# A change to a kernel

A Trainium2 kernel in raw Bass. Each change is traced through the code before it is run; then its result is given, and at the end why.

## The inputs

From the reference program:

~~~python
kernel_name = 'mk_prb_d1_jaxref_r4_4d471f'
_drawn_inputs = setup_inputs
def setup_inputs(seed: int=0):
    np.random.seed(seed)
    _w = jnp.asarray
    def _L0_attn_setup():
        import jax, jax.numpy as jnp
        import numpy as np
        B, T, D, N, R = (2, 512, 256, 16, 64)
        key = jax.random.key(seed)
        ks = jax.random.split(key, 8)
        sc = 0.02
        return {'x': jax.random.normal(ks[0], (B, T, D), jnp.float32), 'W_in': jax.random.normal(ks[1], (2 * D, D), jnp.float32) * sc, 'conv_w': jax.random.normal(ks[2], (D, 3), jnp.float32) * sc, 'W_x': jax.random.normal(ks[3], (R + 2 * N, D), jnp.float32) * sc, 'W_dt': jax.random.normal(ks[4], (D, R), jnp.float32) * sc, 'b_dt': jnp.ones((D,), jnp.float32), 'A_log': jnp.full((D, N), -2.0, jnp.float32), 'D_param': jnp.ones((D,), jnp.float32), 'W_C': jax.random.normal(ks[5], (D, N), jnp.float32) * sc, 'W_out': jax.random.normal(ks[6], (D, D), jnp.float32) * sc}
    _L0_attn_in = _L0_attn_setup()
    def _L0_ffn_setup():
        import jax, jax.numpy as jnp
        import numpy as np
        B, C, D = (2, 512, 256)
        I = 512
        E, K = (8, 2)
        CF = 1.25
        key = jax.random.key(seed)
        k1, k2, k3, k4 = jax.random.split(key, 4)
        scale = 0.02
        return {'hidden_states': jax.random.normal(k1, (B, C, D), jnp.float32), 'Wg': jax.random.normal(k2, (E, D), jnp.float32) * scale, 'W1': jax.random.normal(k3, (E, D, 2 * I), jnp.float32) * scale, 'W2': jax.random.normal(k4, (E, I, D), jnp.float32) * scale}
    _L0_ffn_in = _L0_ffn_setup()
    _d = {'L0_attn_x': _L0_attn_in['x'], 'L0_attn_W_in': _L0_attn_in['W_in'], 'L0_attn_conv_w': _L0_attn_in['conv_w'], 'L0_attn_W_x': _L0_attn_in['W_x'], 'L0_attn_W_dt': _L0_attn_in['W_dt'], 'L0_attn_b_dt': _L0_attn_in['b_dt'], 'L0_attn_A_log': _L0_attn_in['A_log'], 'L0_attn_D_param': _L0_attn_in['D_param'], 'L0_attn_W_C': _L0_attn_in['W_C'], 'L0_attn_W_out': _L0_attn_in['W_out'], 'L0_ffn_Wg': _L0_ffn_in['Wg'], 'L0_ffn_W1': _L0_ffn_in['W1'], 'L0_ffn_W2': _L0_ffn_in['W2']}
    _x0 = _d['L0_attn_x']
    _d['L0_attn_x'] = jax.random.normal(jax.random.fold_in(jax.random.key(seed), 1), (1, 4096, 256), dtype=_x0.dtype)
    del _x0
    return _d
def setup_inputs(seed=0):
    import zlib
    import numpy as np
    out = dict(_drawn_inputs(seed))
    spreads = {'L0_attn_b_dt': (1.0, 0.6), 'L0_attn_A_log': (-2.0, 0.6), 'L0_attn_D_param': (1.0, 0.6)}
    factors = {'L0_attn_W_in': 8.0,
     'L0_attn_conv_w': 8.0,
     'L0_attn_W_x': 8.0,
     'L0_attn_W_C': 8.0,
     'L0_attn_W_out': 8.0,
     'L0_ffn_Wg': 29.056,
     'L0_ffn_W1': 25.376,
     'L0_ffn_W2': 25.32}
    for name, (base, spread) in spreads.items():
        noise = np.random.default_rng([zlib.crc32(name.encode()), seed]).standard_normal(out[name].shape)
        drawn = base * np.exp(spread * noise) if base else spread * noise
        out[name] = jnp.asarray(drawn.astype(out[name].dtype))
    for name, factor in factors.items():
        out[name] = (out[name] * factor).astype(out[name].dtype)
    return out
~~~

## The kernel

This version passes the check below. Parts that the changes do not touch are left out, as marked.

~~~python
import concourse.bass as bass
from concourse import mybir
from contextlib import ExitStack
P = 128
T, D, NS, R = 4096, 256, 16, 64
NE, F, CAP = 8, 512, 1280
TC = 512
NCH, TPC, KD = T // TC, TC // P, D // P
QT = 256
NQ, NA = CAP // QT, F // P
NU = KD * NS
EPS = 1e-5
RC = R + NS
CW, CB, CA, CD, CEND = 0, 6, 8, 40, 42
OUT_OF_BOUNDS = 16384
DX = D + 2
def build(nc, x, w_in, w_out, w_x, w_dtc, wg, par, w1, w2, out):
    f32, f32r, bf16 = mybir.dt.float32, mybir.dt.float32r, mybir.dt.bfloat16
    i32, u32 = mybir.dt.int32, mybir.dt.uint32
    ALU, ACT, AX = mybir.AluOpType, mybir.ActivationFunctionType, mybir.AxisListType.X
    table_in = nc.dram_tensor("expert_in", [NE * CAP, DX], f32, kind="Internal").ap()
    table_out = nc.dram_tensor("expert_out", [2 * T, D], f32, kind="Internal").ap()
    ctx = ExitStack()
    with ctx:
        def sb(name, shape, dt=f32):
            return ctx.enter_context(nc.sbuf_tensor(name, shape, dt))
        def sem(name):
            return ctx.enter_context(nc.semaphore(name))
        ident = sb("ident", [P, P])
        identb = sb("identb", [P, P], bf16)
        before = sb("before", [P, P], bf16)
# ... lines 32 to 58 left out
        rstd = sb("rstd", [P, TPC])
        lg = sb("lg", [P, TPC, NE])
        lg2 = sb("lg2", [P, TPC, NE])
        eq = sb("eq", [P, TPC, NE])
        top = sb("top", [P, TPC, 2])
        code = sb("code", [P, TPC, 2])
        hot = sb("hot", [P, TPC, 2, NE])
        hotb = sb("hotb", [P, TPC, NE], bf16)
        base = sb("base", [P, NE])
        pos = sb("pos", [P, TPC, NE])
        hotpos = sb("hotpos", [P, TPC, 2, NE])
        slot = sb("slot", [P, TPC, 2])
        over = sb("over", [P, TPC, 2])
# ... lines 72 to 80 left out
        sp = sb("sp", [P, TC])
        bsplit = sb("bsplit", [P, TPC, 3 * NS], bf16)
        brest = sb("brest", [P, TPC, NS])
        bT = sb("bT", [3 * NS, TC], bf16)
        drive = sb("drive", [P, 4, TC])
        carry = sb("carry", [P, NU])
        hsum = sb("hsum", [P, TC])
        xres = w_in_sb[:, :, :].rearrange("p k (j d) -> p (k j) d", d=D)
        w1_raw = sb("w1_raw", [P, KD, 2 * F])
        w1_hi = sb("w1_hi", [P, KD, 2 * F], f32r)
        w1_lo = sb("w1_lo", [P, KD, 2 * F], f32r)
        w2_sb = sb("w2_sb", [P, NA, D])
        xe = [sb(f"xe{b}", [P, QT // P, DX]) for b in range(2)]
        xe_hi = sb("xe_hi", [P, KD, QT], f32r)
        xe_lo = sb("xe_lo", [P, KD, QT], f32r)
        hh = [sb(f"hh{b}", [P, NA, QT]) for b in range(3)]
        eo = [sb(f"eo{b}", [P, QT // P, D]) for b in range(2)]
        second = sb("second", [P, QT // P])
        oidx = [sb(f"oidx{q}", [P, QT // P], i32) for q in range(NQ)]
        ps = ctx.enter_context(nc.psum_tensor("ps", [P, 8, 512], f32))
        ps_t = ps[:, 0:2, :]
        ps_x = ps[:, 2:4, :]
        ps_z = ps[:, 4:6, :].rearrange("p b (j d) -> p (b j) d", d=D)
        ps_l = ps[:, 6, 0:TPC * NE].rearrange("p (j e) -> p j e", e=NE)
        ps_r = ps[:, 7, 0:TPC * NE].rearrange("p (j e) -> p j e", e=NE)
        ps_c = ps[:, 7, TPC * NE:(TPC + 1) * NE]
        ps_h = ps[:, 0:4, :].rearrange("p a (g t) -> p a g t", t=QT)
        ps_b = ps[:, 4:6, :]
        m0 = ps[:, 6, :]
        m1 = ps[:, 7, :]
        m0b = m0.bitcast(bf16)
        names = """settled v_sum v_tag v_xin const_ready d_w d_par zero_done zero_out
            var_ready sd_ready xn_ready t_done xnT_ready xc_done xc_kept lg_done hot_ready z_done z_kept
            pos_done idx_ready rows_sent v_self a_self g_self
            pe_t pe_bc pe_s1 pe_s2 pe_dt pe_c pe_xd pe_b pe_bt pe_op
            a_hi a_whi a_dt_read a_abs a_ex a_lg a_c a_proj a_bt a_exp a_gelu a_eo a_xs a_z a_aneg a_gate
            v_lo v_wlo v_dt v_drive v_scan v_conv v_conv_step v_bs v_bs_step v_h v_op v_aneg v_oidx v_total v_gate
            g_u g_group g_step g_y g_y_step g_x
            d_raw d_w2 d_xr""".split()
        S = {n: sem(n) for n in names}
        d_xin = [sem(f"d_xin{h}") for h in range(2)]
        d_scatter = [sem(f"d_scatter{h}") for h in range(2)]
        d_xe = [sem(f"d_xe{b}") for b in range(2)]
        d_send = [sem(f"d_send{b}") for b in range(2)]
        d_rows = [sem(f"d_rows{h}") for h in range(2)]
        d_out = [sem(f"d_out{h}") for h in range(2)]
        def wait(eng, name, value):
            if isinstance(value, int) and value <= 0:
                return
            eng.wait_ge(S[name] if isinstance(name, str) else name, value)
        def sends(it, q):
            return q % 2, (it * 3 + q // 2) if q % 2 == 0 else (it * 2 + q // 2)
        def settle(eng):
            eng.sem_inc(S["settled"], 1)
        def x_rows(c, n=TPC):
            return x[bass.ds(c * TC, n * P), :].rearrange("(j p) d -> p j d", p=P)
        block = ctx.enter_context(nc.Block())
        @block.sync
        def _(sp_):
            e = sp_
            def load_x(c, h):
                e.dma_start(xin[h], x_rows(c)).then_inc(d_xin[h], 16)
            load_x(0, 0)
            load_x(1, 1)
# ... lines 145 to 148 left out
                for h in range(2):
                    e.wait_ge(S["xn_ready"], i * 2 + (h + 1))
                    load_x(i * 2 + (h + 2), h)
            e.dma_start(w_x_sb[:, :, :], w_x).then_inc(S["d_w"], 16)
            e.dma_start(w_out_sb[:, :, :], w_out).then_inc(S["d_w"], 16)
            e.dma_start(w_dtc_sb[:, :], w_dtc).then_inc(S["d_w"], 16)
            def load_w1(i):
                e.dma_start(w1_raw[:, :, :], w1[bass.ds(i * P, P), :].rearrange("p (k f) -> p k f", k=KD)).then_inc(S["d_raw"], 16)
            def load_w2(i):
                e.dma_start(w2_sb[:, :, :], w2[bass.ds(i * P, P), :].rearrange("p (a d) -> p a d", a=NA)).then_inc(S["d_w2"], 16)
            def load_xe(i, q):
                src = table_in[bass.ds(i * CAP + q * QT, QT), :].rearrange("(j p) d -> p j d", p=P)
                e.dma_start(xe[q % 2][:, :, :], src).then_inc(d_xe[q % 2], 16)
            load_w1(0)
            load_w2(0)
            wait(e, "rows_sent", 2 + NCH)
            load_xe(0, 0)
            def step(it, first, last):
                if not last:
                    wait(e, "v_wlo", it * NA + NA)
                    load_w1(it + 1)
                if not first:
                    wait(e, "g_x", it)
                    e.dma_start(xres, x_rows(it - 1)).then_inc(S["d_xr"], 16)
                for q in range(NQ):
                    if q < NQ - 1:
                        wait(e, "pe_t", it * NQ + (q if q else -1))
                        wait(e, "v_oidx", it * NQ + (q if q else -1))
                        load_xe(it, q + 1)
                    elif not last:
                        wait(e, "pe_t", it * NQ + NQ)
                        wait(e, "v_oidx", it * NQ + NQ)
                        load_xe(it + 1, 0)
                    if q == 1 and not first:
                        wait(e, "pe_s2", it * NQ)
                        load_w2(it)
            step(0, True, False)
            with e.Fori(1, NCH - 1) as it:
                step(it, False, False)
            step(NCH - 1, False, True)
            wait(e, "g_x", NCH)
            e.dma_start(xres, x_rows(NCH - 1)).then_inc(S["d_xr"], 16)
            for b in range(2):
                e.wait_ge(d_send[b], 32 * SENDS[b])
            wait(e, "g_y", 2 * NCH)
            wait(e, "v_scan", NCH * NU)
            with e.Fori(0, NCH // 2) as i:
                for h in range(2):
                    c = i * 2 + h
                    e.wait_ge(S["v_total"], c + 1)
                    for k in range(2):
                        src = table_out[bass.ds(c * TC + k * T, TC), :].rearrange("(j p) d -> p j d", p=P)
                        e.dma_start(rows[:, h, :, k, :], src).then_inc(d_rows[h], 16)
        @block.gpsimd
        def _(g):
            cnt = [0]
            def inc(ins):
                cnt[0] += 1
                ins.then_inc(S["const_ready"], 1)
            inc(g.memset(zeros, 0.0))
            inc(g.memset(yy[:, :, :], 0.0))
            inc(g.memset(ident[:, :], 0.0))
            inc(g.memset(before[:, :], 1.0))
            inc(g.memset(onesb[:, :], 1.0))
# ... lines 213 to 217 left out
            inc(g.iota(tag[:, :], pattern=[[P, T // P]], base=-OUT_OF_BOUNDS, channel_multiplier=1,
                       allow_small_or_imprecise_dtypes=True))
            inc(g.iota(desc[:, :, :], pattern=[[0, TPC], [-1, NE]], base=NE, channel_multiplier=0,
                       allow_small_or_imprecise_dtypes=True))
            wait(g, "const_ready", cnt[0])
            inc(g.affine_select(out=ident[:, :], in_=ident[:, :], compare_op=ALU.not_equal, fill=1.0,
                                base=0, pattern=[[-1, P]], channel_multiplier=1))
            inc(g.affine_select(out=before[:, :], in_=before[:, :], compare_op=ALU.is_gt, fill=0.0,
# ... lines 226 to 233 left out
            g.sem_inc(S["g_x"], 1)
# ... lines 235 to 248 left out
            def drive_job(J, m):
                wait(g, "v_dt", J + 1)
                wait(g, "g_y", J - 1)
                g.tensor_tensor(uu[:, m, :], dt[:, m, :], xs[:, m, :], ALU.mult).then_inc(S["g_u"], 1)
                g.tensor_scalar(dx[:, m, :], xs[:, m, :], par_sb[:, CD + m:CD + m + 1], 0.0, ALU.mult, ALU.add).then_inc(S["g_u"], 1)
            def group(it, G):
                b, m = G % 2, G // 4
# ... lines 256 to 261 left out
                if G % 4 == 0:
                    wait(g, "g_y", it * 2 + m)
                    g.tensor_tensor(hsum[:, :], state[:, b, 0, :], state[:, b, 1, :], ALU.add).then_inc(S["g_group"], 1)
                    group.n += 2
                else:
                    g.tensor_tensor(state[:, b, 0, :], state[:, b, 0, :], state[:, b, 1, :], ALU.add).then_inc(S["g_step"], 1)
                    wait(g, "g_step", it * G_STEPS + group.n + 3)
# ... lines 269 to 271 left out
            def y_job(it, m):
                J = it * 2 + m
                wait(g, "g_group", it * 8 + 4 * (m + 1))
                wait(g, "a_c", J + 1)
                wait(g, "pe_op", it * 2)
                g.tensor_tensor(hsum[:, :], hsum[:, :], cc[:, m, :], ALU.mult).then_inc(S["g_y_step"], 1)
                wait(g, "g_y_step", J + 1)
                g.tensor_tensor(yy[:, m, :], hsum[:, :], dx[:, m, :], ALU.add).then_inc(S["g_y"], 1)
            def add_x(c):
                wait(g, "v_op", c * 2 + 2)
                wait(g, "d_xr", (c + 1) * 16)
                zc = z[:, bass.ds(c * TPC, TPC), :]
                g.tensor_tensor(zc, zc, xres, ALU.add).then_inc(S["g_x"], 1)
            def send(it, q):
                b, before_ = sends(it, q)
                wait(g, "a_eo", it * NQ + (q + 1))
                wait(g, "v_oidx", it * NQ + (q + 1))
                settle(g)
                for j in range(QT // P):
                    g.indirect_dma_start(table_out, bass.IndirectOffsetOnAxis(ap=oidx[q][:, j:j + 1].bitcast(u32), axis=0),
                                         eo[b][:, j, :], None, bounds_check=2 * T - 1, oob_is_err=False).then_inc(d_send[b], 16)
            drive_job(0, 0)
            def step(it, first, last):
                group.n = 0
                drive_job(it * 2 + 1, 1)
                for G in range(8):
                    if G in (0, 1) and not first:
                        send(it - 1, 3 + G)
                    if G == 3:
                        if first:
                            wait(g, "zero_out", 16 * ZERO_OUT_DMAS)
                        send(it, 0)
                    group(it, G)
                    if G == 3:
                        y_job(it, 0)
                    if G == 4 and not first:
                        add_x(it - 1)
                    if G == 4:
                        send(it, 1)
                    if G == 5 and not last:
                        drive_job(it * 2 + 2, 0)
                    if G == 6:
                        send(it, 2)
                y_job(it, 1)
                assert group.n == G_STEPS
# ... lines 317 to 324 left out
        def _(a):
# ... lines 326 to 332 left out
            def deviation(c):
                a.wait_ge(S["var_ready"], c + 1)
                a.activation(sd[:, :], mv[:, :, 1], ACT.Sqrt).then_inc(S["sd_ready"], 1)
            def keep_xnT(c, h):
                a.wait_ge(S["t_done"], c + 1)
                a.wait_ge(S["z_done"], c + 1)
                a.activation(xnT[h], ps_t, ACT.Copy).then_inc(S["xnT_ready"], 1)
            def keep_xc(c):
                a.wait_ge(S["xc_done"], c + 1)
                a.activation(xc[:, :, bass.ds(c * TC + 1, TC)], ps_x, ACT.Copy).then_inc(S["xc_kept"], 1)
# ... lines 343 to 356 left out
            def split_w(i, q4, part):
                if q4 is not None:
                    wait(a, "pe_s1", q4 + part + 1)
                if part == 0:
                    wait(a, "d_raw", i * 16 + 16)
                dst = w1_hi[:, :, :].rearrange("p k (g f) -> p k g f", g=2)[:, :, :, part * P:(part + 1) * P]
                src = w1_raw[:, :, :].rearrange("p k (g f) -> p k g f", g=2)[:, :, :, part * P:(part + 1) * P]
                for k in range(KD):
                    a.activation(dst[:, k], src[:, k], ACT.Copy).then_inc(S["a_whi"], 1)
            def dt_job(J, m):
                b = par_sb[:, CB + m:CB + m + 1]
                wait(a, "pe_dt", J + 1)
                wait(a, "v_dt", J)
                wait(a, "g_u", 2 * J - 2)
                a.activation(sp[:, :], m0, ACT.Abs, bias=b).then_inc(S["a_abs"], 1)
                a.activation(dt[:, m, :], m0, ACT.Relu, bias=b).then_inc(S["a_dt_read"], 1)
                wait(a, "a_abs", J + 1)
                a.activation(sp[:, :], sp[:, :], ACT.Exp, scale=-1.0).then_inc(S["a_ex"], 1)
                wait(a, "a_ex", J + 1)
                a.activation(sp[:, :], sp[:, :], ACT.Ln, bias=1.0).then_inc(S["a_lg"], 1)
            def c_job(J, m):
                wait(a, "pe_c", J + 1)
                wait(a, "g_y", J - 1)
                a.activation(cc[:, m, :], m0, ACT.Copy).then_inc(S["a_c"], 1)
            def silu_xs(c):
                wait(a, "v_conv", c * 2 + 2)
                a.activation(xs[:, :, :], xs[:, :, :], ACT.Silu).then_inc(S["a_xs"], 1)
            def proj_out(c):
                wait(a, "pe_xd", c + 1)
                a.activation(proj[:, :], m0[0:RC, :], ACT.Copy).then_inc(S["a_proj"], 1)
            def bt_out(c):
                wait(a, "pe_bt", c + 1)
                a.activation(bT[:, :], m0b[0:3 * NS, 0:TC], ACT.Copy).then_inc(S["a_bt"], 1)
            a.wait_ge(S["idx_ready"], NCH)
            a.activation(gap[:, :], gap[:, :], ACT.Exp).then_inc(S["a_gate"], 1)
            silu_xs(0)
            for part in range(NA):
                split_w(0, None, part)
            proj_out(0)
# ... lines 396 to 400 left out
            def high(it, q):
                wait(a, "pe_t", it * NQ + (q + 1))
                a.activation(xe_hi[:, :, :], m0.rearrange("p (k t) -> p k t", t=QT), ACT.Copy).then_inc(S["a_hi"], 1)
            def exps(it, n):
                for _ in range(min(n, NU - exps.u)):
                    u = exps.u
                    exps.u += 1
                    if u % NS == 0:
                        wait(a, "v_dt", it * 2 + (u // NS + 1))
                    wait(a, "v_scan", it * NU + (u - 7))
                    a.activation(decay[:, u % 8, :], dt[:, u // NS, :], ACT.Exp, scale=a_neg[:, u:u + 1]).then_inc(S["a_exp"], 1)
            def eo_out(it, q):
                b, uses = sends(it, q)
                wait(a, "pe_s2", it * NQ + (q + 1))
                wait(a, d_send[b], uses * 32)
                a.activation(eo[b][:, :, :], m1.rearrange("p (j d) -> p j d", d=D), ACT.Copy).then_inc(S["a_eo"], 1)
            high(0, 0)
            def step(it, first, last):
                exps.u = 0
                exps(it, 4)
                for q in range(NQ):
                    if q >= 2:
                        eo_out(it, q - 2)
                    elif not first:
                        eo_out(it - 1, q + 3)
                    if q == 0:
                        dt_job(it * 2 + 1, 1)
                    if q == 2 and not last:
                        proj_out(it + 1)
                    exps(it, 2)
                    if q == 0:
                        c_job(it * 2 + 1, 1)
                    if q == 3 and not last:
                        dt_job(it * 2 + 2, 0)
                        c_job(it * 2 + 2, 0)
                    exps(it, 2 if q else 1)
                    if q == 1:
                        zc = z[:, bass.ds(it * TPC, TPC), :]
                        if not last:
                            silu_xs(it + 1)
                        a.activation(zc, zc, ACT.Silu).then_inc(S["a_z"], 1)
                    wait(a, "pe_s1", it * (NQ * NA) + NA * (q + 1))
                    wait(a, "pe_s2", it * NQ + (q - 1))
                    a.activation(hh[HB[q]][:, :, :], ps_h[:, :, 0, :], ACT.Gelu).then_inc(S["a_gelu"], 1)
                    if q < NQ - 1:
                        high(it, q + 1)
                    elif not last:
                        high(it + 1, 0)
                        for part in range(NA):
                            split_w(it + 1, it * (NQ * NA) + 4 * NA, part)
                    exps(it, 3 if q < 2 else 2)
                exps(it, NU)
                if not last:
                    bt_out(it + 1)
            step(0, True, False)
            with a.Fori(1, NCH - 1) as it:
# ... lines 457 to 469 left out
        def _(v):
            def statistics(c, h, n):
                v.wait_ge(d_xin[h], n * 16 + 16)
                for j in range(TPC):
                    v.bn_stats(stats[:, j, :], xin[h][:, j, :]).then_inc(S["v_self"], 1)
                v.wait_ge(S["v_self"], c * V0 + TPC)
                settle(v)
                for j in range(TPC):
                    v.bn_aggr(mv[:, j, :], stats[:, j, :]).then_inc(S["v_self"], 1)
                v.wait_ge(S["v_self"], c * V0 + 2 * TPC)
                v.tensor_scalar(mv[:, :, 1], mv[:, :, 1], EPS, None, ALU.add).then_inc(S["var_ready"], 1)
            def normalise(c, h):
                v.wait_ge(S["sd_ready"], c + 1)
                v.reciprocal(rstd[:, :], sd[:, :]).then_inc(S["v_self"], 1)
                v.wait_ge(S["v_self"], c * V0 + 2 * TPC + 1)
                v.wait_ge(S["rows_sent"], c + 1)
                for j in range(TPC):
                    last = v.tensor_scalar(xn[h][:, j, 0:D], xin[h][:, j, :], mv[:, j, 0:1], rstd[:, j:j + 1],
                                           ALU.subtract, ALU.mult)
                last.then_inc(S["xn_ready"], 1)
            def route(c, h):
                n = [0]
                def link(ins):
                    n[0] += 1
                    ins.then_inc(S["g_self"], 1)
                    v.wait_ge(S["g_self"], c * VR + n[0])
                def bc(ap):
                    return ap.unsqueeze(2).to_broadcast([P, TPC, NE])
# ... lines 498 to 519 left out
                v.scalar_tensor_tensor(sidx[h][:, :].rearrange("p (j k) -> p j k", k=2), code[:, :, :], -float(CAP), tmp2[:, :, :],
                                       ALU.mult, ALU.add).then_inc(S["idx_ready"], 1)
                v.wait_ge(S["z_done"], c + 3)
                v.tensor_copy(z[:, bass.ds(c * TPC, TPC), :], ps_z).then_inc(S["z_kept"], 1)
# ... lines 524 to 538 left out
            def conv(c):
# ... lines 540 to 542 left out
                for tap in range(3):
                    for m in range(KD):
                        src = xc[:, m, bass.ds(c * TC + tap, TC)]
                        w = par_sb[:, CW + 3 * m + tap:CW + 3 * m + tap + 1]
                        if tap == 0:
                            v.tensor_scalar(xs[:, m, :], src, w, None, ALU.mult).then_inc(S["v_conv_step"], 1)
                        else:
                            v.wait_ge(S["v_conv_step"], n + (2 * (tap - 1) + m + 1))
                            v.scalar_tensor_tensor(xs[:, m, :], src, w, xs[:, m, :], ALU.mult, ALU.add)\
                             .then_inc(S["v_conv_step" if tap == 1 else "v_conv"], 1)
            def b_split(c):
                src = m0[:, 0:TPC * NS].rearrange("p (j n) -> p j n", n=NS)
                hi, mid, lo = (bsplit[:, :, r * NS:(r + 1) * NS] for r in range(3))
                wait(v, "pe_b", c + 1)
                v.tensor_copy(hi, src).then_inc(S["v_bs_step"], 1)
                v.wait_ge(S["v_bs_step"], c * 3 + 1)
                v.tensor_tensor(brest[:, :, :], src, hi, ALU.subtract).then_inc(S["v_bs_step"], 1)
                v.wait_ge(S["v_bs_step"], c * 3 + 2)
                v.tensor_copy(mid, brest[:, :, :]).then_inc(S["v_bs_step"], 1)
                v.wait_ge(S["v_bs_step"], c * 3 + 3)
                v.tensor_tensor(lo, brest[:, :, :], mid, ALU.subtract).then_inc(S["v_bs"], 1)
            def dt_out(J, m):
                wait(v, "a_lg", J + 1)
                v.scalar_tensor_tensor(dt[:, m, :], dt[:, m, :], 1e-5, sp[:, :], ALU.add, ALU.add).then_inc(S["v_dt"], 1)
            def split_w(i, part):
                wait(v, "a_whi", i * (2 * NA) + 2 * (part + 1))
                for k in range(KD):
                    dst, raw, hi = (t[:, :, :].rearrange("p k (g f) -> p k g f", g=2)[:, k, :, part * P:(part + 1) * P]
                                    for t in (w1_lo, w1_raw, w1_hi))
                    last = v.tensor_tensor(dst, raw, hi, ALU.subtract)
                last.then_inc(S["v_wlo"], 1)
            conv(0)
            wait(v, "a_aneg", 1)
            v.tensor_scalar(a_neg[:, :], a_neg[:, :], -1.0, None, ALU.mult).then_inc(S["v_aneg"], 1)
            wait(v, "a_gate", 1)
            v.tensor_scalar(gate[:, :, 0], gap[:, :], 1.0, None, ALU.add).then_inc(S["v_gate"], 1)
            wait(v, "v_gate", 1)
            v.reciprocal(gate[:, :, 0], gate[:, :, 0]).then_inc(S["v_gate"], 1)
            wait(v, "v_gate", 2)
            v.tensor_tensor(gate[:, :, 1], gate[:, :, 0], gap[:, :], ALU.mult).then_inc(S["v_gate"], 1)
            wait(v, "v_gate", 3)
            v.tensor_tensor(gate[:, :, :], gate[:, :, :], kept[:, :, :], ALU.mult).then_inc(S["v_gate"], 1)
            b_split(0)
            for part in range(NA):
                split_w(0, part)
            dt_out(0, 0)
            wait(v, "rows_sent", 2 + NCH)
            wait(v, "z_done", 2 + NCH)
            def low(it, q):
                b, N = q % 2, it * NQ + (q + 1)
                wait(v, "a_hi", N)
                v.tensor_tensor(xe_lo[:, :, :], m0.rearrange("p (k t) -> p k t", t=QT), xe_hi[:, :, :],
                                ALU.subtract).then_inc(S["v_lo"], 1)
                v.tensor_scalar(second[:, :], xe[b][:, :, D + 1], desc[:, 0, bass.ds(it, 1)], float(T),
                                ALU.not_equal, ALU.mult).then_inc(S["v_tag"], 1)
                sb_, uses = sends(it - 1, q)
                wait(v, d_send[sb_], (uses + 1) * 32)
                wait(v, "v_tag", N)
                v.scalar_tensor_tensor(oidx[q][:, :], xe[b][:, :, D], float(OUT_OF_BOUNDS), second[:, :],
                                       ALU.add, ALU.add).then_inc(S["v_oidx"], 1)
            def drive_unit(it, u):
                if u % NS == 0:
                    wait(v, "g_u", (it * 2 + (u // NS + 1)) * 2)
                wait(v, "pe_bc", it * NU + (u + 1))
                v.tensor_tensor(drive[:, u % 4, :], ps_b[:, u % 2, :], uu[:, u // NS, :], ALU.mult).then_inc(S["v_drive"], 1)
            def units(it, n):
                for _ in range(n):
                    u = units.u
                    units.u += 1
                    if u + 1 < NU:
                        drive_unit(it, u + 1)
                    if u % 4 == 0:
                        wait(v, "g_group", it * 8 + (u // 4 - 1))
                    wait(v, "a_exp", it * NU + (u + 1))
                    wait(v, "v_drive", it * NU + (u + 1))
                    v.tensor_tensor_scan(state[:, (u // 4) % 2, u % 4, :], decay[:, u % 8, :], drive[:, u % 4, :],
                                         carry[:, u:u + 1], ALU.mult, ALU.add).then_inc(S["v_scan"], 1)
            def project_out(c, half):
                wait(v, "pe_op", c * 2 + (half + 1))
                wait(v, "a_z", c + 1)
                zc = z[:, bass.ds(c * TPC + 2 * half, 2), :]
                v.tensor_tensor(zc, zc, m1.rearrange("p (j d) -> p j d", d=D), ALU.mult).then_inc(S["v_op"], 1)
            low(0, 0)
            def step(it, first, last):
                units.u = 0
                drive_unit(it, 0)
                for q in range(NQ):
                    units(it, 3 if q == 2 else 4)
                    if q == 0:
                        dt_out(it * 2 + 1, 1)
                    if q == 0 and not last:
                        conv(it + 1)
                    if q in (1, 2) and not first:
                        project_out(it - 1, q - 1)
                    if q == 2 and not last:
                        b_split(it + 1)
                    if q == 3 and not last:
                        dt_out(it * 2 + 2, 0)
                    wait(v, "a_gelu", it * NQ + (q + 1))
                    v.tensor_tensor(hh[HB[q]][:, :, :], hh[HB[q]][:, :, :], ps_h[:, :, 1, :], ALU.mult).then_inc(S["v_h"], 1)
                    if q < NQ - 1:
                        low(it, q + 1)
                    elif not last:
                        low(it + 1, 0)
                        for part in range(NA):
                            split_w(it + 1, part)
                    units(it, 3 if q < 3 else 2)
                assert units.u == NU
            step(0, True, False)
            with v.Fori(1, NCH - 1) as it:
                step(it, False, False)
            step(NCH - 1, False, True)
            for half in range(2):
                project_out(NCH - 1, half)
            v.sem_inc(S["v_total"], 2)
            v.wait_ge(S["g_x"], NCH + 1)
            with v.Fori(0, NCH // 2) as i:
                for h in range(2):
                    c = i * 2 + h
                    v.wait_ge(d_rows[h], i * 32 + 32)
                    for k in range(2):
                        for j in range(TPC):
                            gk = gate[:, bass.ds(c * TPC + j, 1), k]
                            zj = z[:, bass.ds(c * TPC + j, 1), :].rearrange("p j d -> p (j d)")
                            if k == 0:
                                v.scalar_tensor_tensor(rows[:, h, j, 0, :], rows[:, h, j, 0, :], gk, zj, ALU.mult, ALU.add).then_inc(S["v_sum"], 1)
                            else:
                                v.wait_ge(S["v_sum"], c * TPC + (j + 1))
                                last = v.scalar_tensor_tensor(zj, rows[:, h, j, 1, :], gk, rows[:, h, j, 0, :], ALU.mult, ALU.add)
                    last.then_inc(S["v_total"], 1)
        @block.tensor
        def _(pe):
            mm = nc.tensor.matmul
            pe.sem_inc(S["z_done"], 2)
            wait(pe, "const_ready", N_CONST)
            wait(pe, "d_w", 32)
            def transpose_x(c, h):
                pe.wait_ge(S["xn_ready"], c + 1)
                for k in range(KD):
                    for j in range(TPC):
                        last = nc.tensor.transpose(ps_t[:, k, j * P:(j + 1) * P], xn[h][:, j, k * P:(k + 1) * P], ident[:, :])
                last.then_inc(S["t_done"], 1)
# ... lines 685 to 717 left out
            def dt_product(J, m, prev):
                wait(pe, *prev)
                mm(m0, w_dtc_sb[0:R, m * P:(m + 1) * P], proj[0:R, :], start=True, stop=True).then_inc(S["pe_dt"], 1)
            def c_product(J, m):
                wait(pe, "a_dt_read", J + 1)
                mm(m0, w_dtc_sb[R:RC, m * P:(m + 1) * P], proj[R:RC, :], start=True, stop=True).then_inc(S["pe_c"], 1)
            def x_dbl(c, prev):
                wait(pe, *prev)
                wait(pe, "a_xs", c + 1)
                for k in range(KD):
                    last = mm(m0[0:RC, :], w_x_sb[:, k, 0:RC], xs[:, k, :], start=k == 0, stop=k == KD - 1)
                last.then_inc(S["pe_xd"], 1)
            def b_product(c):
                wait(pe, "a_proj", c + 1)
                for j in range(TPC):
                    for k in range(KD):
                        last = mm(m0[:, j * NS:(j + 1) * NS], xs[:, k, j * P:(j + 1) * P], w_x_sb[:, k, RC:RC + NS], start=k == 0, stop=k == KD - 1)
                last.then_inc(S["pe_b"], 1)
            def b_transpose(c, prev):
                wait(pe, *prev)
                wait(pe, "v_bs", c + 1)
                settle(pe)
                for j in range(TPC):
                    last = nc.tensor.transpose(m0b[0:3 * NS, j * P:(j + 1) * P], bsplit[:, j, :], identb[:, :])
                last.then_inc(S["pe_bt"], 1)
            wait(pe, "d_w", 80)
            x_dbl(0, ("hot_ready", 1 + NCH))
            b_product(0)
            dt_product(0, 0, ("v_bs", 1))
            c_product(0, 0)
            b_transpose(0, ("a_c", 1))
            wait(pe, "xc_kept", 1 + NCH)
            wait(pe, "z_kept", 1 + NCH)
            wait(pe, "idx_ready", NCH)
            def transposes(it, q, prev):
                wait(pe, *prev)
                per = 3 if q % 2 == 0 else 2
                wait(pe, d_xe[q % 2], (it * per + (q // 2 + 1)) * 16)
                for k in range(KD):
                    for j in range(QT // P):
                        last = nc.tensor.transpose(m0[:, k * QT + j * P:k * QT + (j + 1) * P], xe[q % 2][:, j, k * P:(k + 1) * P], ident[:, :])
                last.then_inc(S["pe_t"], 1)
            def broadcast(it, n=1):
                for _ in range(n):
                    u = broadcast.u
                    if u == NU:
                        return
                    broadcast.u += 1
                    if u == 0:
                        wait(pe, "a_bt", it + 1)
                    wait(pe, "v_drive", it * NU + (u - 1))
                    mm(ps_b[:, u % 2, :], select[:, u % NS, :], bT[:, :], start=True, stop=True).then_inc(S["pe_bc"], 1)
            def first_product(it, q, a):
                if a == 0:
                    wait(pe, "v_h", it * NQ + q)
                    wait(pe, "v_lo", it * NQ + (q + 1))
                if q == 0:
                    wait(pe, "v_wlo", it * NA + (a + 1))
                for part in range(2):
                    c0 = part * F + a * P
                    n = 0
                    for k in range(KD):
                        for w, xx in ((w1_hi, xe_hi), (w1_hi, xe_lo), (w1_lo, xe_hi)):
                            last = mm(ps_h[:, a, part, :], w[:, k, c0:c0 + P], xx[:, k, :], start=n == 0, stop=n == 3 * KD - 1)
                            n += 1
                last.then_inc(S["pe_s1"], 1)
            def second_product(it, q, j):
                if j == 0:
                    wait(pe, "v_h", it * NQ + (q + 1))
                    if q == 0:
                        wait(pe, "d_w2", it * 16 + 16)
                for a in range(NA):
                    last = mm(m1[:, j * D:(j + 1) * D], hh[HB[q]][:, a, j * P:(j + 1) * P], w2_sb[:, a, :], start=a == 0, stop=a == NA - 1)
                if j == QT // P - 1:
                    last.then_inc(S["pe_s2"], 1)
            def out_product(c, half):
                wait(pe, "g_y", c * 2 + 2)
                for j in range(2):
                    t0 = (2 * half + j) * P
                    for m in range(KD):
                        last = mm(m1[:, j * D:(j + 1) * D], yy[:, m, t0:t0 + P], w_out_sb[:, m, :], start=m == 0, stop=m == KD - 1)
                last.then_inc(S["pe_op"], 1)
            transposes(0, 0, ("a_bt", 1))
            def step(it, first, last):
                broadcast.u = 0
                for q in range(NQ):
                    for a in range(NA):
                        first_product(it, q, a)
                        if q == 0 and a == 0:
                            dt_product(it * 2 + 1, 1, ("a_bt", it + 1))
                            if not first:
                                wait(pe, "v_lo", it * NQ + 1)
                        if q == 0 and a == 2:
                            c_product(it * 2 + 1, 1)
                        if q in (1, 2) and a == 1 and not first:
                            wait(pe, "a_eo", it * NQ + (q - 1))
                            out_product(it - 1, q - 1)
                        if q == 2 and a == 0 and not last:
                            x_dbl(it + 1, ("v_lo", it * NQ + 3))
                        if q == 2 and a == 2 and not last:
                            b_product(it + 1)
                        if q == 3 and a == 1 and not last:
                            dt_product(it * 2 + 2, 0, ("v_lo", it * NQ + 4))
                        if q == 3 and a == 2 and not last:
                            c_product(it * 2 + 2, 0)
                        broadcast(it)
                    if q == 0:
                        transposes(it, 1, ("a_c", it * 2 + 2))
                    elif q == 2 and not last:
                        transposes(it, 3, ("v_bs", it + 2))
                    elif q == 3 and not last:
                        transposes(it, 4, ("a_c", it * 2 + 3))
                    elif q < NQ - 1:
                        transposes(it, q + 1, ("v_lo", it * NQ + (q + 1)))
                    elif not last:
                        transposes(it + 1, 0, ("v_lo", it * NQ + NQ))
                    broadcast(it)
                    if q in (1, 2) and not first:
                        wait(pe, "v_op", (it - 1) * 2 + q)
                    else:
                        wait(pe, "a_eo", it * NQ + (q - 1))
                    for j in range(QT // P):
                        if q:
                            second_product(it, q - 1, j)
                        elif not first:
                            second_product(it - 1, NQ - 1, j)
                        if j == 0 or q < 2:
                            broadcast(it)
                assert broadcast.u == NU
                if not last:
                    b_transpose(it + 1, ("v_lo", it * NQ + (NQ + 1)))
# ... lines 849 to 852 left out
            wait(pe, "a_eo", NCH * NQ - 1)
            for j in range(QT // P):
                second_product(NCH - 1, NQ - 1, j)
            wait(pe, "a_eo", NCH * NQ)
            out_product(NCH - 1, 0)
            wait(pe, "v_op", 2 * NCH - 1)
            out_product(NCH - 1, 1)
N_CONST = 18
ZERO_DMAS = 12
NZ = NE * CAP * DX // P // ZERO_DMAS
ZERO_OUT_DMAS = 16
NZO = 2 * T * D // P // ZERO_OUT_DMAS
HB = (0, 1, 0, 1, 2)
SENDS = (3 * NE, 2 * NE)
V0 = 2 * TPC + 1
VR = 19
G_STEPS = 22
def kernel(**inputs):
    import numpy as np
    import concourse.bacc as bacc
    from concourse.bass_utils import run_bass_kernel_spmd
    def cols(w):
        w = np.asarray(w)
        return np.ascontiguousarray(w.reshape(KD, P, -1).transpose(1, 0, 2))
    i = {k: np.asarray(v) for k, v in inputs.items()}
    w_x = i["L0_attn_W_x"]
# ... lines 879 to 881 left out
    arrays = {
# ... lines 883 to 888 left out
        "par": np.ascontiguousarray(par),
        "w1": np.ascontiguousarray(i["L0_ffn_W1"].reshape(NE, KD, P, 2 * F).transpose(0, 2, 1, 3).reshape(NE * P, -1)),
        "w2": np.ascontiguousarray(i["L0_ffn_W2"].reshape(NE, NA, P, D).transpose(0, 2, 1, 3).reshape(NE * P, -1)),
    }
    nc = bacc.Bacc("TRN2", target_bir_lowering=False, num_devices=1)
    f32 = mybir.dt.float32
    aps = [nc.dram_tensor(n, a.shape, f32, kind="ExternalInput").ap() for n, a in arrays.items()]
    out = nc.dram_tensor("out", [T, D], f32, kind="ExternalOutput").ap()
    build(nc, *aps, out)
    r = run_bass_kernel_spmd(nc, [arrays], core_ids=[0])
    return r.results[0]["out"].reshape(1, T, D)
~~~

## The check

Each version is built for the chip and then run in the instruction-level simulator with its race detector on. The run must end, and the outputs must be finite and agree with the reference within bounds. A version can fail by a data race, a semaphore race, a deadlock, NaN or inf, wrong values, a read of memory that it has not written, or a refusal by the build. The simulator fills memory that was never written with NaN and refuses most reads of bytes that still belong to an earlier tile.

## Change 1, to the kernel above

~~~diff
--- before.py
+++ after.py
@@ -163,25 +163,23 @@
             load_w2(0)
             wait(e, "rows_sent", 2 + NCH)
             load_xe(0, 0)
+            load_xe(0, 1)
+            def next_xe(it, q):
+                wait(e, "pe_t", it * NQ + (q - 1))
+                wait(e, "v_oidx", it * NQ + (q - 1))
+                load_xe(it + q // NQ, q % NQ)
             def step(it, first, last):
+                if not first:
+                    wait(e, "pe_s2", it * NQ)
+                    load_w2(it)
+                    wait(e, "g_x", it)
+                    e.dma_start(xres, x_rows(it - 1)).then_inc(S["d_xr"], 16)
+                next_xe(it, 2)
                 if not last:
                     wait(e, "v_wlo", it * NA + NA)
                     load_w1(it + 1)
-                if not first:
-                    wait(e, "g_x", it)
-                    e.dma_start(xres, x_rows(it - 1)).then_inc(S["d_xr"], 16)
-                for q in range(NQ):
-                    if q < NQ - 1:
-                        wait(e, "pe_t", it * NQ + (q if q else -1))
-                        wait(e, "v_oidx", it * NQ + (q if q else -1))
-                        load_xe(it, q + 1)
-                    elif not last:
-                        wait(e, "pe_t", it * NQ + NQ)
-                        wait(e, "v_oidx", it * NQ + NQ)
-                        load_xe(it + 1, 0)
-                    if q == 1 and not first:
-                        wait(e, "pe_s2", it * NQ)
-                        load_w2(it)
+                for q in range(3, NQ if last else NQ + 2):
+                    next_xe(it, q)
             step(0, True, False)
             with e.Fori(1, NCH - 1) as it:
                 step(it, False, False)
~~~

### Trace

1. The diff, hunk by hunk (one hunk, sync queue).
- After `load_xe(0, 0)`, `load_xe(0, 1)` is added: `xe[1]`, `d_xe[1]`.
- New `next_xe(it, q)` waits `pe_t` and `v_oidx` for `it * NQ + (q - 1)`, then calls `load_xe(it + q // NQ, q % NQ)`: `xe[0/1]`, `d_xe[0/1]`.
- `load_w2(it)` moves to the head of the step, behind `pe_s2 >= it*NQ`: `w2_sb`, `d_w2`.
- The `xres` load follows it, behind `g_x >= it`: `d_xr`.
- `next_xe(it, 2)` comes before the `load_w1(it + 1)` pair: `w1_raw`, `d_raw`, `v_wlo`.
- The old q loop, with its waits, becomes `range(3, NQ if last else NQ + 2)`, so each step loads (it,2), (it,3), (it,4), and when not last also (it+1,0) and (it+1,1).

2. The preload. Nothing has used `xe[1]` before `load_xe(0, 1)`. Its rows in `table_in` are guarded by `wait(e, "rows_sent", 2 + NCH)`, which stands ahead of both loads. `transposes(0, 1)` waits `d_xe[1] >= (0*2 + 0 + 1)*16 = 16`, which is this load. The old code's wait for this load at it=0 was for -1 and was skipped, so nothing was lost here.

3. Does moving `load_w2` to the head starve anything? For it=1 it waits for `pe_s2 >= 5`, made by `second_product(0, 4)` on the tensor queue inside step 1, q=0.
- Ahead of it there, `first_product(1, 0, a)` needs `w1` of step 1, whose raw load was issued in step 0.
- `transposes(1, 1)` needs (1,1), which step 0 issues as its trip q=6.
- The gelu and `a_eo` waits there depend on products issued in step 0.
None needs a DMA queued behind this wait, so no cycle appears in the printed lines. Overwriting `w2_sb` is safe: `pe_s2 = 5` is attached to the last matmul of `second_product(0, 4)`, and MATMULs complete in program order (the Trainium skill, "TensorE: Matmul & The Clock Gate"). The first reader of the new weights, `second_product(1, 0)`, waits `d_w2 >= 32`.

4. `xres` at it=1 waits `g_x >= 1`, met by `g.sem_inc(S["g_x"], 1)`. At it=2 it waits 2, from `add_x(0)`, which runs in step 1 at G=4 and needs `d_xr >= 16`, the load issued in step 1. The chain advances. The load now also waits for `pe_s2`, but `add_x(it-1)` already waits `v_op >= it*2`, which needs `project_out(it-1, 1)` at q=2 on the vector queue, later than `pe_s2 = it*5`. No loop.

5. `load_w1(it + 1)` keeps its `v_wlo >= it*4 + 4` and now sits behind `next_xe(it, 2)` and, when not first, behind the `load_w2` and `xres` loads with their waits. That needs `pe_t >= 5it+1` and `v_oidx >= 5it+1`, made by `transposes(it, 0)` and `low(it, 0)`. Both have their data from the earlier step, or from the preload at it=0. The load still comes before the `split_w(it+1, ...)` that consumes it, and `d_raw` counts are unchanged.

6. The ring of two `xe` buffers, counted by hand. `load_xe` picks `xe[q % 2]` from the q inside the expert, so the sequence of buffers for it=0 is 0,1,0,1,0 and it=1 begins again at 0. The order is therefore not a strict alternation: (0,4) and (1,0) are consecutive and both use `xe[0]`. What does `next_xe` wait for?
- q=2: `pe_t >= 1`, `v_oidx >= 1`; the previous holder of `xe[0]` is (0,0), the first transpose. Enough.
- q=3: `>= 2`; `xe[1]` was held by (0,1). Enough.
- q=4: `>= 3`; `xe[0]` was held by (0,2). Enough.
- q=5: loads (1, 0) into `xe[0]` with `>= 4`. The holder is (0,4), the fifth tile, whose transposes raise `pe_t` to 5. One short.
- q=6: loads (1, 1) into `xe[1]` with `>= 5`; holder (0,3), the fourth. More than enough.
The removed branch had `wait(e, "pe_t", it * NQ + NQ)` and the same for `v_oidx` before `load_xe(it + 1, 0)`: that is 5. It went with the block.

7. Can some other wait order the q=5 load behind the readers of (0,4)? The sync queue ahead of it holds only `pe_t >= 4`, `v_oidx >= 4`, `v_wlo >= 4` and earlier ones. `pe_t = 4` is `transposes(0, 3)`, issued at the end of tensor trip q=2. `v_oidx = 4` is `low(0, 3)`, at the end of vector trip q=2. The readers of (0,4) are `transposes(0, 4)`, at the end of tensor trip q=3 after all four `first_product(0, 3, a)`, and `low(0, 4)`, which reads `xe[b][:, :, D + 1]` and `xe[b][:, :, D]` with b=0. Both come later than what was waited for. Hence the write of `xe[0]` by (1,0) is unordered with both reads.

8. Is even the load of (0,4) known to have landed when (1,0) is issued? Only `wait(pe, d_xe[q % 2], ...)` in `transposes(0, 4)` watches it, for `(0*3 + 3)*16 = 48`, and nothing on the sync queue depends on that. `transposes(0, 3)` watches `d_xe[1]`. So two DMA writes to the same bytes of `xe[0]` are in flight unordered. The Trainium skill, "DMA: Bandwidth & Descriptors", says two DMAs through one engine or queue are not ordered and that the completion semaphore is the ordering available. The write-write pair is met as soon as (1,0) starts.

9. Consequences for the semaphore and the values. The wait for 48 on `d_xe[0]` can also be filled by increments of the (1,0) load, since both add 16 to that semaphore, so the count no longer names one DMA. On the likely timing (1,0) lands well before `transposes(0, 4)` runs, so tile 4 of expert 0 would be replaced by expert 1's rows and tags, giving wrong values as well. Both follow from the same missing count.

10. Middle and last trips. At it=3, q=5 waits 19 while (3,4) is the 20th tile: the same fault. At it=7 the range stops at q=4, so the loads (7,3) and (7,4) wait 37 and 38, and both are sound. Seven of the eight steps carry the fault. The left-out parts (partly left out: chunk, conv, group, kernel, route) do not bear on this wait.

11. Weighing. No hang was found, and the moved `w2`, `xres` and `w1` loads hold. The fault is certain on every schedule: `load_xe(it + 1, 0)` writes `xe[0]` ordered neither with the DMA of (it,4) nor with its readers, first at it=0. The shared count on `d_xe[0]` is a possible second report, but it is met at a later wait, and wrong values come only at the end. The forecast is a data race on `xe[0]`.

Verdict before the run: it fails with a data race (chance of passing: 3 in 100).

### Result

The version failed with a data race.

~~~text
RaceCondition: Single-core race (core 0)
WRITE(xe0) without proper synchronization with prior op WRITE(xe0) that updates d_xe0 to 48, but this WRITE only waited on d_xe0 >= 32. Both are SDMA packets (numbered per (queue, engine) ring, over the whole run, in the order their producers registered them): prior is packets on HWDGE queue of SP (qSPDynamicHW) engines 0,1,2,3,4,5,6,7,8,9,10,11,12,13,14,15 (#21 on engine 0); current is packets on HWDGE queue of SP (qSPDynamicHW) engines 0,1,2,3,4,5,6,7,8,9,10,11,12,13,14,15 (#22 on engine 0): same ring (engine 0), but no packet from #21 up to (not including) #22 carries DMB or WB, and a bit o [cut]
Prior Instruction I-106 :  SP DMACopy wait:S[v_oidx]>=3 out=[dt.float32@xe0_set:[[516, 128], [258, 2], [1, 258]]] in=[dt.float32@expert_in_set+264192:[[258, 128], [33024, 2], [1, 258]]] queue=qSPDynamicHW mode=Copy oob_is_err=True cce_op=AluOpType.bypass single_packet=False ant_dge_precooked=True  update:S[d_xe0]+=16
Current Instruction I-109 :  SP DMACopy wait:S[v_oidx]>=4 out=[dt.float32@xe0_set:[[516, 128], [258, 2], [1, 258]]] in=[dt.float32@expert_in_set+330240:[[258, 128], [33024, 2], [1, 258]]] queue=qSPDynamicHW mode=Copy oob_is_err=True cce_op=AluOpType.bypass single_packet=False ant_dge_precooked=True  update:S[d_xe0]+=16
~~~

## Trying a fix

Trace steps 6 to 8 found this fault. The prior write, `d_xe0` to 48 behind `v_oidx` 3, is tile (0,4); the current, behind 4, is `next_xe(0, 5)`. It needs counts of 5, implying that load 48 landed. The message is cut at "a bit o".

~~~diff
--- before.py
+++ after.py
@@ -166,6 +166,7 @@
             load_xe(0, 1)
             def next_xe(it, q):
-                wait(e, "pe_t", it * NQ + (q - 1))
-                wait(e, "v_oidx", it * NQ + (q - 1))
+                used = NQ if q == NQ else q - 1
+                wait(e, "pe_t", it * NQ + used)
+                wait(e, "v_oidx", it * NQ + used)
                 load_xe(it + q // NQ, q % NQ)
             def step(it, first, last):
~~~

For q = 2 to 6 the counts become 1, 2, 3, 5, 5, covering each buffer's last holder and, through `transposes`, its landed load and its wait on `d_xe`. Both producers of count 5 need only tile (it,4), already issued. The head wait `pe_s2` in the next step needs (it+1,1), also issued by then. A cycle through the left-out lines or a second race behind the moved loads is the remaining risk, and looks small. Chance of passing: 90 in 100.

The patched version passed the check.

The run agrees with the forecast of a pass. The patch cures the fault; it was not run on a chip. It gives up issuing (it+1,0) before the readers of (it,4) are done. The preload of (0,1) and the moved loads stay.

"Both producers of count 5 need only tile (it,4)" holds for tile loads alone: `transposes(it, 4)` also waits on `a_c`, and `low(it, 4)` on `a_hi` and `d_send`.

## Why change 1 failed

A buffer's next load must be ordered after the landing of the load before it, since one ring does not order a write after an earlier write, and after that buffer's last reader. The message reports the first of these, between loads (0,4) and (1,0). Before the change, the `it * NQ + NQ` waits on `pe_t` and `v_oidx` supplied both across the trip boundary, because `transposes(it, 4)` raises `pe_t` only after its own wait on `d_xe[0]`.

A chip could be harmed: either load may land last, and (1,0) may overwrite rows that `transposes(0, 4)` and `low(0, 4)` have yet to read (not run).

The trace in hindsight. The forecast of a data race on `xe[0]` was right. Step 6 decided it, by setting the holder (0,4) against a wait of 4, and step 8 named the write-write pair that the message prints. Step 10's numbers hold on a recount: 19 against the 20th tile at it=3, waits of 37 and 38 at it=7, and seven steps out of eight.

Step 9's timing, with (1,0) landing "well before `transposes(0, 4)` runs", is a guess, and its wrong values were not seen in a run. Its shared count on `d_xe[0]` is harmless in the patched version: (1,0) is issued only after `transposes(0, 4)` has waited for 48, so its increments are ordered after that wait.

To carry over. When loads are issued earlier over buffers picked by an index that restarts each trip, find the last holder of each buffer across the trip boundary and compare its count with the wait. With an odd number of tiles and `q % 2`, the last tile of one trip and the first of the next share a buffer.
